# A change to a kernel

A Trainium2 kernel in Tile for eight cores. Each change is traced through the code before it is run; then its result is given, and at the end why.

## The inputs

From the reference program:

~~~python
kernel_name = 'mk_adj_preln_d4_adj_r2_f86ce2'
~~~

The reference program's inputs, by name, type and shape, before any split over the cores:

~~~text
x: bfloat16 [64, 128, 256]
adj: bfloat16 [64, 128, 128]
nodemask: bfloat16 [64, 128]
L0_gnn_Wqk: bfloat16 [256, 512]
L0_gnn_Wv: bfloat16 [256, 256]
L1_gnn_Wq_w: bfloat16 [256, 256]
L1_gnn_Wq_b: bfloat16 [256]
L1_gnn_Wk_w: bfloat16 [256, 256]
L1_gnn_Wk_b: bfloat16 [256]
L1_gnn_Wv_w: bfloat16 [256, 256]
L1_gnn_Wv_b: bfloat16 [256]
L2_gnn_w: bfloat16 [256, 256]
L2_gnn_a: bfloat16 [256]
L3_gnn_W1: bfloat16 [512, 256]
L3_gnn_b1: bfloat16 [512]
L3_gnn_gamma: bfloat16 [512]
L3_gnn_beta: bfloat16 [512]
L3_gnn_W2: bfloat16 [256, 512]
L3_gnn_b2: bfloat16 [256]
~~~

## The kernel

This version passes the check below. Parts that the changes do not touch are left out, as marked.

~~~python
import concourse.bass as bass
from concourse import mybir
from concourse.libnrt import CoreAddress, get_dma_mask_from_physical, logical_to_physical_core_id
ALL8 = ("core_a", "core_b", "hbm")
BF16 = mybir.dt.bfloat16
F32 = mybir.dt.float32
A = mybir.AluOpType
AF = mybir.ActivationFunctionType
EPS = 1e-5
G = 2
NG = 8 // G
D = 256
W = G * 128
HANDICAP = (0, 1600, 3700, 5700)
BONUS = {'dm': 700, 'nm0': 1500, 'ss0': 3000, 'var0': 700, 'var2': -1500, 'nm2': 3000, 'BDHT2': 700, 'mm_zz1TTxh1': -1500, 'gsum': -1500, 's23': -800, 'zz1': -3000, 'brep': 700, 'lk': 6000, 'h1': 700, 'nmu': 2300, 'ss1': 1500, 'nmean3': 700, 'ss3': -3000, 'mq': -1500, 'nm3': 3000, 'mm_rT2rT2rT2rT2w2Tw2T': 700, 'wa': 700, 'nmean0': -700, 'mm_z2': 3000, 'zz2': 1500, 'xh0': -1500, 'mhot0': 1500, 'mm_BDHT3': 1500, 'hT0': -1500}
def input_shard_spec():
    return {"x": (ALL8, None, None), "adj": (ALL8, None, None), "nodemask": (ALL8, None)}
def flat(t):
    return t[:].rearrange("p a b -> p (a b)")
class Bank:
    def __init__(self, shape, dt):
        self.shape, self.dt = shape, dt
        self.left, self.end, self.slot, self.tile = 0, 0.0, None, None
        self.last = {}
    def __getitem__(self, idx):
        return self.tile[idx]
class Op:
    def __init__(self, idx, alts, group):
        self.idx, self.alts, self.group = idx, alts, group
        self.preds, self.succs, self.banks = set(), [], []
        self.prio = self.ready = 0.0
        self.eng = self.start = self.end = None
class Plan:
    def __init__(self):
        self.ops, self.writer, self.readers, self.arrive, self.group = [], {}, {}, {}, 0
    def load(self, key, t):
        self.arrive[key] = t
    def add(self, alts, r=(), w=()):
        op = Op(len(self.ops), alts, self.group)
        key = w[0] if isinstance(w[0], tuple) else (w[0],)
        if isinstance(key[0], Bank):
            op.name = "mm_" + "".join(k[0] + (str(k[1]) if len(k) > 2 else "") for k in r if isinstance(k, tuple) and isinstance(k[0], str))
        else:
            op.name = key[0] + (str(key[1]) if len(key) > 2 else "")
        for k in r:
            b = k[0] if isinstance(k, tuple) else k
            if k in self.writer:
                op.preds.add(self.writer[k])
            elif k in self.arrive:
                op.ready = max(op.ready, self.arrive[k])
            else:
                raise KeyError(k)
            if isinstance(b, Bank) and b not in op.banks:
                op.banks.append(b)
        for k in w:
            b = k[0] if isinstance(k, tuple) else k
            if isinstance(b, Bank) and b not in op.banks:
                op.banks.append(b)
            if k in self.writer:
                op.preds.add(self.writer[k])
            self.writer[k] = op
        op.preds.discard(op)
        for b in op.banks:
            b.left += 1
        for p in op.preds:
            p.succs.append(op)
        self.ops.append(op)
        return op
    @staticmethod
    def cost(eng, c, rate=0.52):
        return c * rate if eng == "T" else c
    def order(self, filler):
# ... lines 73 to 82 left out
        def ready_on(op, e):
            t = op.ready
            for p in op.preds:
                t = max(t, p.end + LAG[p.eng + e])
            return t
        while avail:
# ... lines 89 to 135 left out
            for b in op.banks:
# ... lines 137 to 139 left out
                if b.left == 0:
                    held[b.slot], slots[b.slot] = False, b.end
            avail.remove(op)
            done.append(op)
# ... lines 144 to 148 left out
class PeClock:
    TICK, FIRST, ENTRY = 3413.33, 1900.0, 3060
    def __init__(self):
        self.cols = {}
    def tick(self, t):
        return int((t - self.FIRST + self.TICK) // self.TICK)
    def rate(self, k):
        if self.cols.get(k - 1, 0) < self.ENTRY:
            return 0.8333
        return 0.42 if self.cols.get(k - 2, 0) < self.ENTRY else 0.516
    def walk(self, t, cols, commit):
        while cols > 0:
# ... lines 161 to 171 left out
            if cols > 1e-6:
                t = edge + 1e-3
            else:
                break
        return t
    def peek(self, t, cols):
        return cols * self.rate(self.tick(t))
    def run(self, t, cols):
        return self.walk(t, cols, True)
    def fill(self, t0, t1):
        if t1 - t0 < 350 or not 3500 < t0 < FILL_UNTIL:
            return 0
        k = self.tick(t0)
        done = (t0 - (self.FIRST + (k - 1) * self.TICK)) / self.TICK
        if self.cols.get(k, 0) > self.ENTRY * 1.1 * done + 300:
            return 0
        return min(512, int((t1 - t0 - 200) / self.rate(k)) // 64 * 64)
LAG = {
    "TT": 0.0, "TV": 200.0, "TS": 200.0, "TP": 200.0,
    "VT": 165.0, "VV": 130.0, "VS": 135.0, "VP": 160.0,
    "ST": 180.0, "SV": 150.0, "SS": 150.0, "SP": 180.0,
    "PT": 120.0, "PV": 80.0, "PS": 85.0, "PP": 60.0,
}
SLACK = 700.0
FILL_UNTIL = 45000.0
LOAD = {'T': 1.0, 'V': 2.5, 'S': 1.82, 'P': 1.3}
LOOK = 100
def kernel(tc, ins, outs):
    nc = tc.nc
    out = outs[0]
    V, S, P, T = nc.vector, nc.scalar, nc.gpsimd, nc.tensor
    POOL, SP = mybir.EngineType.Pool, mybir.EngineType.SP
    with (
        tc.tile_pool(name="const", bufs=1) as cp,
        tc.tile_pool(name="work", bufs=1) as wp,
        tc.tile_pool(name="psum", bufs=1, space=bass.MemoryType.PSUM) as pp,
    ):
        S.preload_act_table_set("exp_and_others")
        plan = Plan()
        def bank(dt=F32, n=512):
            return Bank([128, n], dt)
        def ctile(shape, name, dt=BF16):
            return cp.tile(shape, dt, name=name)
        tiles = {}
        def wtile(g, shape, name, dt=BF16):
            if (g, name) not in tiles:
                tiles[g, name] = wp.tile(shape, dt, name=f"{name}_{g}")
            return tiles[g, name]
        def v_ps(n, ptr=0):
            return 65 + 1.042 * n + 60 * ptr
        def v_ps16(n):
            return 65 + 0.521 * n
        def v_fast(n, ptr=0):
            return 67 + 0.27 * n + 60 * ptr
        def v_tt(n):
            return 67 + 0.53 * n
        def a_ps(n, extra=0):
            return 52 + 0.835 * n + 93 * extra
        def a_sb(n, extra=0):
            return 94 + 0.835 * n + 93 * extra
        def p_z(n):
            return 315 + 0.83 * n
        def p_tt(n):
            return 145 + 1.87 * n
        VT = 70
        PT = 148
        xs, adjs = [], []
        for g in range(NG):
            xs.append(wtile(g, [128, G, D], "x0"))
        adj = ctile([128, 8, 128], "adj")
        clock = [1470.0]
        def arrived(key, nbytes):
            clock[0] += max(nbytes / 360.0, 50.0) + 15
            plan.load(key, clock[0] + 920)
        def load_group(g):
            nc.sync.dma_start(xs[g][:], ins["x"][g * G : (g + 1) * G].rearrange("g n d -> n g d"))
            arrived(("x0", g), G * 65536)
        def load_w(name, rows, cols):
            t = ctile([128, rows // 128, cols], "w_" + name)
            nc.sync.dma_start(t[:], ins[name][:, :].rearrange("(c p) n -> p c n", p=128))
            arrived(name, rows * cols * 2)
            return t
# ... lines 254 to 256 left out
        def load_row(name, n):
            t = rowbuf[:, used[0] : used[0] + n]
            nc.sync.dma_start(rowbuf[0:1, used[0] : used[0] + n], ins[name][:].rearrange("(o n) -> o n", o=1))
            used[0] += n
            arrived(name, 110000)
            return t
# ... lines 263 to 291 left out
        def mm(cols, calls, r, w):
            plan.add({"T": (cols, calls)}, r, w)
        def dve(cost, fn, r, w):
            plan.add({"V": (cost, fn)}, r, w)
        def act(cost, fn, r, w):
            plan.add({"S": (cost, fn)}, r, w)
        def pool(cost, fn, r, w):
            plan.add({"P": (cost, fn)}, r, w)
        def evac(dst, src, n, r, w, relu=False, bf=False):
            if relu:
                fv = lambda: V.tensor_scalar(dst(), src(), 0.0, None, A.max)
            else:
                fv = lambda: V.tensor_copy(dst(), src())
            fs = lambda: S.activation(dst(), src(), AF.Relu if relu else AF.Copy)
            plan.add({"V": (v_ps16(n) if bf else v_ps(n), fv), "S": (a_ps(n), fs)}, r, w)
        def tr(dst, src):
            T.matmul(dst, src, ident[: src.shape[0], : src.shape[0]], is_transpose=True)
        ident = ctile([128, 128], "ident")
        def mk_ident():
            P.memset(ident[:], 1.0)
            P.affine_select(
                out=ident[:], in_=ident[:], compare_op=A.is_equal, fill=0.0, base=0,
                pattern=[[-1, 128]], channel_multiplier=1,
            )
# ... lines 316 to 321 left out
        pool(800, lambda: P.memset(mhot[:], 0.0), [], ["mhot0"])
        def rep(src, n, rkey, name):
            t = ctile([128, n, 128], name)
            def f(e):
                def go():
                    for k in range(n):
                        e.tensor_copy(t[:, k, :], src[:, k : k + 1].to_broadcast([128, 128]))
                return go
            plan.add({"P": (240 * n, f(P)), "V": (200 * n, f(V))}, [rkey], [name])
            return t
# ... lines 332 to 334 left out
        def f():
            for _ in range(6):
                T.matmul(warm[:], dummy[:, 0:128], dummy[:], start=True, stop=True)
# ... lines 338 to 342 left out
                def f(h=h):
                    for a in (2 * h, 2 * h + 1):
                        for d in range(2):
                            tr(pt[:, a * 256 + d * 128 : a * 256 + (d + 1) * 128], wqk[:, d, a * 128 : (a + 1) * 128])
# ... lines 347 to 353 left out
            def f():
                for d in range(2):
                    for a in range(2):
                        T.matmul(pm[:, d * 256 : (d + 1) * 256], wqkT[:, a, d * 128 : (d + 1) * 128], wqkT[:, 2 + a, :], start=a == 0, stop=a == 1)
# ... lines 358 to 361 left out
            def f():
                for k in range(G):
                    V.tensor_scalar(mhot[:, :, k, k], pmk[:, 0:8].rearrange("p (g k) -> p g k", k=G)[:, :, k], 1.0 / 16.0, None, A.mult)
# ... lines 365 to 369 left out
            def f():
                for d in range(2):
                    for o in range(2):
                        T.matmul(pm[:, d * 256 : (d + 1) * 256], wq1[:, o, d * 128 : (d + 1) * 128], wk1[:, o, :], start=o == 0, stop=o == 1)
# ... lines 374 to 377 left out
            def f():
                for d in range(2):
                    for o in range(2):
                        tr(pt[:, d * 256 + o * 128 : d * 256 + (o + 1) * 128], wv1[:, o, d * 128 : (d + 1) * 128])
# ... lines 382 to 384 left out
            def f():
                for o in range(2):
                    T.matmul(pb[:, o : o + 1], bqr[:, o * 128 : (o + 1) * 128], ones[:, 0:1], start=True, stop=True)
# ... lines 388 to 391 left out
            def f():
                for o in range(2):
                    T.matmul(pb[:, 256:512], bqrep[:, o, :], wk1[:, o, :], start=o == 0, stop=o == 1)
# ... lines 395 to 397 left out
                {"V": (331, lambda: V.tensor_scalar(crow[:], pb[:, 256:512], 1.0 / 128.0, None, A.mult)),
                 "S": (266, lambda: S.activation(crow[:], pb[:, 256:512], AF.Copy, scale=1.0 / 128.0))},
# ... lines 400 to 402 left out
        def prep_l2():
            pa = bank()
            mm(256, lambda: T.matmul(pa[:, 0:256], ones[:, 0:128], ar, start=True, stop=True), ["ones", "L2_gnn_a"], [pa])
            wa = ctile([128, 2], "wa", F32)
            junk = ctile([128, 256], "junk_wa")
            for d in range(2):
                dve(
                    350,
                    lambda d=d: V.tensor_tensor_reduce(junk[:], w2[:, d, :], pa[:, 0:256], 1.0, 0.0, A.mult, A.add, wa[:, d : d + 1]),
                    [pa, "L2_gnn_w"], ["wa"],
                )
            return dict(warep=rep(wa, 2, "wa", "warep"))
        def prep_l3():
# ... lines 416 to 418 left out
                def f(d=d):
                    for h in range(4):
                        tr(pt[:, d * 512 + h * 128 : d * 512 + (h + 1) * 128], w31[:, h, d * 128 : (d + 1) * 128])
# ... lines 422 to 431 left out
            for o in range(2):
# ... lines 433 to 436 left out
                )
                dve(VT, lambda o=o: V.tensor_scalar(gsum[:, o : o + 1], gsum[:, o : o + 1], -1.0 / 512.0, None, A.mult), [("gsum", o)], [("gmean", o)])
                plan.add(
                    {"V": (263, lambda o=o: V.tensor_scalar(wgc[:, o, :], wg[:, o, :], gsum[:, o : o + 1], None, A.add)),
                     "S": (615, lambda o=o: S.activation(wgc[:, o, :], wg[:, o, :], AF.Identity, bias=gsum[:, o : o + 1]))},
                    [("gmean", o)], [("wgc", o)],
                )
            w2T = ctile([128, 4, 256], "w2T")
            pt2 = bank(BF16, 1024)
            for k in range(2):
                def f(k=k):
                    for h in (2 * k, 2 * k + 1):
                        for o in range(2):
                            tr(pt2[:, h * 256 + o * 128 : h * 256 + (o + 1) * 128], wgc[:, o, h * 128 : (h + 1) * 128])
                mm(512, f, [("wgc", 0), ("wgc", 1), "ident"], [(pt2, k)])
                evac(
                    lambda k=k: w2T[:, 2 * k : 2 * k + 2, :].rearrange("p a d -> p (a d)"),
                    lambda k=k: pt2[:, k * 512 : (k + 1) * 512], 512, [(pt2, k)], [("w2T", k)], bf=True,
# ... lines 455 to 462 left out
            def f():
                for hc in range(4):
                    T.matmul(pb1[:, hc : hc + 1], b1r[:, hc * 128 : (hc + 1) * 128], ones[:, 0:1], start=True, stop=True)
            mm(150, f, ["L3_gnn_b1", "ones"], [pb1])
            b1col = ctile([128, 4], "b1col", F32)
            dve(VT, lambda: V.tensor_copy(b1col[:], pb1[:, 0:4]), [pb1], ["b1col"])
            brep = rep(bsum, 2, "bsum", "brep")
            pbt = bank()
            def f():
                for o in range(2):
                    T.matmul(pbt[:, o * 128 : (o + 1) * 128], brep[:, o, :], ident[:], start=True, stop=True)
            mm(256, f, ["brep", "ident"], [pbt])
            betaB = ctile([128, 256], "betaB")
            evac(lambda: betaB[:], lambda: pbt[:, 0:256], 256, [pbt], ["betaB"])
            return dict(w1T=w1T, w2T=w2T, betaB=betaB, b1col=b1col)
        def normalize(g, L, x, xk, var, nmean, rk):
            rs = wtile(g, [128, G], f"rstd{L}", F32)
            nm = wtile(g, [128, G], f"nm{L}", F32)
            z = wtile(g, [128, G, D], f"z{L % 2}")
            pool(664, lambda: P.tensor_tensor(rs[:], var[:], mhalf[:], A.pow), [rk, "mhalf"], [("rs", L, g)])
            plan.add(
                {"P": (PT, lambda: P.tensor_tensor(nm[:], nmean[:], rs[:], A.mult)),
                 "V": (VT, lambda: V.tensor_tensor(nm[:], nmean[:], rs[:], A.mult))},
                [("rs", L, g)], [("nm", L, g)],
            )
            for i in range(G):
                a = lambda i=i: (z[:, i], x[:, i], rs[:, i : i + 1], nm[:, i : i + 1])
                def fp(a=a):
                    o, x_, r_, n_ = a()
                    P.tensor_scalar(o, x_, r_, n_, A.mult, A.add)
                def fv(a=a):
                    o, x_, r_, n_ = a()
                    V.tensor_scalar(o, x_, r_, n_, A.mult, A.add)
                def fs(a=a):
                    o, x_, r_, n_ = a()
                    S.activation(o, x_, AF.Identity, scale=r_, bias=n_)
                plan.add(
                    {"P": (p_z(D), fp), "V": (v_fast(D, 2), fv), "S": (a_sb(D, 2), fs)},
                    [xk(i), ("rs", L, g), ("nm", L, g)], [("z", L, g, i)],
                )
            return z
        def layernorm_first(g):
            x = xs[g]
            if g >= 2:
                s1 = wtile(g, [128, G], "s1_0", F32)
                s2 = wtile(g, [128, G], "s2_0", F32)
                jk = wtile(g, [128, D], "sqjunkS0")
                for i in range(G):
                    act(400, lambda i=i: S.activation(jk[:], x[:, i], AF.Copy, accum_out=s1[:, i : i + 1]), [("x0", g)], [("x", 0, g, i)])
                    act(
                        400, lambda i=i: S.activation(jk[:], x[:, i], AF.Square, scale=1.0 / 16.0, accum_out=s2[:, i : i + 1]),
                        [("x0", g)], [("s2", 0, g, i)],
                    )
                return layernorm(g, 0, x, s1, s2)
            st = wtile(g, [128, G, 6], "bnst", F32)
            mv = wtile(g, [128, G, 2], "mv", F32)
            for i in range(G):
                dve(335, lambda i=i: V.bn_stats(st[:, i], x[:, i]), [("x0", g)], [("st", g, i)])
                dve(75, lambda i=i: V.bn_aggr(mv[:, i], st[:, i]), [("st", g, i)], [("mv", g, i)])
            nmean = wtile(g, [128, G], "nmean0", F32)
            var = wtile(g, [128, G], "var0", F32)
            dve(
                2 * VT,
                lambda: (V.tensor_scalar(var[:], mv[:, :, 1], EPS, None, A.add), V.tensor_scalar(nmean[:], mv[:, :, 0], -1.0, None, A.mult)),
                [("mv", g, i) for i in range(G)], [("var", 0, g)],
            )
            return normalize(g, 0, x, lambda i: ("x0", g), var, nmean, ("var", 0, g))
        def layernorm(g, L, x, s1, s2):
            nmean = wtile(g, [128, G], f"nmean{L}", F32)
            q = wtile(g, [128, G], f"q{L}", F32)
            var = wtile(g, [128, G], f"var{L}", F32)
            ks1 = [("x", L, g, i) for i in range(G)]
            m2 = wtile(g, [128, G], f"m2_{L}", F32)
            def fp():
                P.tensor_tensor(m2[:], nmean[:], nmean[:], A.mult)
                P.tensor_scalar(q[:], m2[:], -1.0, EPS, A.mult, A.add)
            def fv():
                V.tensor_tensor(m2[:], nmean[:], nmean[:], A.mult)
                V.tensor_scalar(q[:], m2[:], -1.0, EPS, A.mult, A.add)
            plan.add(
                {"V": (VT, lambda: V.tensor_scalar(nmean[:], s1[:], -1.0 / D, None, A.mult)),
                 "P": (PT, lambda: P.tensor_scalar(nmean[:], s1[:], -1.0 / D, 1.0, A.mult, A.mult))},
                ks1, [("nmean", L, g)],
            )
            plan.add({"V": (2 * VT + 55, fv), "P": (2 * PT, fp)}, [("nmean", L, g)], [("q", L, g)])
            plan.add(
                {"V": (VT, lambda: V.tensor_tensor(var[:], q[:], s2[:], A.add)),
                 "P": (PT, lambda: P.tensor_tensor(var[:], q[:], s2[:], A.add))},
                [("q", L, g)] + [("s2", L, g, i) for i in range(G)], [("var", L, g)],
            )
            return normalize(g, L, x, lambda i: ("x", L, g, i), var, nmean, ("var", L, g))
        def residual(g, L, src, scale, x, xk, r):
            xn = wtile(g, [128, G, D], f"x{L}")
            s1 = wtile(g, [128, G], f"s1_{L}", F32)
            s2 = wtile(g, [128, G], f"s2_{L}", F32)
            for i in range(G):
                dve(
                    v_ps(D, 1) + 8,
                    lambda i=i: V.scalar_tensor_tensor(
                        xn[:, i], src(i), scale(i), x[:, i], A.mult, A.add, accum_out=s1[:, i : i + 1]
                    ),
                    r(i) + [xk(i)], [("x", L, g, i)],
                )
                jka = wtile(g, [128, D], f"sqjunkS{i}")
                jkv = wtile(g, [128, D], f"sqjunkV{i}")
                def fs(i=i, jk=jka):
                    S.activation(jk[:], xn[:, i], AF.Square, scale=1.0 / 16.0, accum_out=s2[:, i : i + 1])
                def fv(i=i, jk=jkv):
                    V.tensor_tensor_reduce(jk[:], xn[:, i], xn[:, i], 1.0 / 256.0, 0.0, A.mult, A.add, s2[:, i : i + 1])
                plan.add({"S": (a_sb(D, 1), fs), "V": (345, fv)}, [("x", L, g, i)], [("s2", L, g, i)])
            return xn, s1, s2
        def transposed_relu(g, L, z):
            pt = bank(BF16, 1024)
            for i in range(G):
                def f(i=i):
                    for c in range(2):
                        tr(pt[:, c * W + i * 128 : c * W + (i + 1) * 128], z[:, i, c * 128 : (c + 1) * 128])
                mm(256, f, [("z", L, g, i), "ident"], [(pt, i)])
            hT = wtile(g, [128, 2, W], f"hT{L % 2}")
            evac(lambda: flat(hT), lambda: pt[:, 0 : 2 * W], 2 * W, [(pt, i) for i in range(G)], [("hT", L, g)], relu=True, bf=True)
            return hT
        def proj_T(g, L, hT, m, mk, bias_row=None, bk=()):
            pg = bank()
            for e in range(2):
                def f(e=e):
                    o = pg[:, e * W : (e + 1) * W]
                    if bias_row is not None:
                        T.matmul(o, bias_row[:, e * 128 : (e + 1) * 128], ones[:, 0:W], start=True, stop=False)
                    for d in range(2):
                        T.matmul(o, m[:, d, e * 128 : (e + 1) * 128], hT[:, d, :], start=bias_row is None and d == 0, stop=d == 1)
                mm(2 * W + (W if bias_row is not None else 0), f, [("hT", L, g), mk, *bk], [(pg, e)])
            gT = wtile(g, [128, 2, W], f"gT{L}")
            evac(lambda: flat(gT), lambda: pg[:], 2 * W, [(pg, 0), (pg, 1)], [("gT", L, g)])
            return gT
        def values(g, L, hT, w, wk, bias_row=None, bk=()):
            pv = bank()
            for i in range(G):
                def f(i=i):
                    o = pv[:, i * D : (i + 1) * D]
                    if bias_row is not None:
                        T.matmul(o, ones[:, 0:128], bias_row, start=True, stop=False)
                    for d in range(2):
                        T.matmul(o, hT[:, d, i * 128 : (i + 1) * 128], w[:, d, :], start=bias_row is None and d == 0, stop=d == 1)
                mm(2 * D + (D if bias_row is not None else 0), f, [("hT", L, g), wk, *bk], [(pv, i)])
            return pv
        def values_sb(g, L, *args):
            pv = values(g, L, *args)
            vs = wtile(g, [128, G, D], "vs")
            evac(lambda: flat(vs), lambda: pv[:], G * D, [(pv, i) for i in range(G)], [("vs", L, g)])
            return vs
        def graph_structure():
            pt = bank(BF16, 1024)
            def f():
                for i in range(8):
                    tr(pt[:, i * 128 : (i + 1) * 128], adj[:, i, :])
            mm(1024, f, ["adj", "ident"], [pt])
            aT = ctile([128, 8, 128], "aT")
            H = ctile([128, 8, 128], "H")
            HT = ctile([128, 8, 128], "HT")
# ... lines 622 to 625 left out
            def f():
                for i in range(8):
                    T.matmul(pd[:, i : i + 1], HT[:, i, :], aT[:, i, 0:1], start=True, stop=True)
                    T.matmul(pd[:, 8 + i : 9 + i], H[:, i, :], ones[:, 0:1], start=True, stop=True)
                    T.matmul(pd[:, 16 + i : 17 + i], aT[:, i, :], ones[:, 0:1], start=True, stop=True)
            mm(24 * 35, f, ["H", "HT", "aT", "ones"], [(pd, "d")])
            dd = ctile([128, 24], "dd", F32)
            dm = ctile([128, 16], "dm", F32)
            dn = ctile([128, 16], "dn", F32)
            dve(85, lambda: V.tensor_copy(dd[:], pd[:, 0:24]), [(pd, "d")], ["dd"])
            dve(VT, lambda: V.tensor_scalar(dm[:], dd[:, 0:16], 1.2e-38, None, A.max), ["dd"], ["dm"])
            dve(165, lambda: V.reciprocal(dm[:], dm[:]), ["dm"], ["dr"])
            dve(80, lambda: V.scalar_tensor_tensor(dn[:], dd[:, 0:16], 0.0, dm[:], A.is_gt, A.mult), ["dr"], ["dn"])
            return aT, H, HT, dd, dn
        def hypergraph(g, H, HT, dn):
            dg = wtile(g, [128, G, 128], "dg")
            BDHT = wtile(g, [128, G, 128], "BDHT")
            p2 = bank()
            for i in range(G):
                n = g * G + i
                plan.add(
                    {"P": (340, lambda i=i, n=n: P.tensor_scalar(dg[:, i], ident[:], dn[:, n : n + 1], 1.0, A.mult, A.mult)),
                     "V": (163, lambda i=i, n=n: V.tensor_scalar(dg[:, i], ident[:], dn[:, n : n + 1], None, A.mult))},
                    ["dn", "ident"], [("dg", g, i)],
                )
                mm(128, lambda i=i, n=n: T.matmul(p2[:, i * 128 : (i + 1) * 128], H[:, n], dg[:, i], start=True, stop=True), [("dg", g, i), "H"], [(p2, i)])
                c = lambda i=i, n=n: (BDHT[:, i], p2[:, i * 128 : (i + 1) * 128], dn[:, 8 + n : 9 + n])
                def fs(c=c):
                    o, s_, p_ = c()
                    S.activation(o, s_, AF.Copy, scale=p_)
                def fv(c=c):
                    o, s_, p_ = c()
                    V.tensor_scalar(o, s_, p_, None, A.mult)
                plan.add({"S": (a_ps(128, 1), fs), "V": (v_ps(128, 1), fv)}, [(p2, i), "dn"], [("BDHT", g, i)])
            pu = bank()
            for i in range(G):
                n = g * G + i
                mm(128, lambda i=i, n=n: T.matmul(pu[:, i * 128 : (i + 1) * 128], HT[:, n], BDHT[:, i], start=True, stop=True), [("BDHT", g, i), "HT"], [(pu, i)])
            TT = wtile(g, [128, G, 128], "TT")
            evac(lambda: flat(TT), lambda: pu[:, 0:W], W, [(pu, i) for i in range(G)], [("TT", g)])
            return TT
        def layer0(g, z, aT, w):
            hT = transposed_relu(g, 0, z)
# ... lines 669 to 671 left out
                def f(i=i):
                    sl = slice(i * 128, (i + 1) * 128)
                    for d in range(2):
                        T.matmul(pS[:, sl], hT[:, d, sl], tT[:, d, sl], start=d == 0, stop=d == 1)
# ... lines 676 to 678 left out
            def f():
                for i in range(G):
                    T.matmul(pS[:, 256:384], mhot[:, g, i, :], prod[:, i, :], start=i == 0, stop=i == G - 1)
            mm(256, f, [("prod", g), "mhot"], [(pS, "w")])
            wr = wtile(g, [G, 128], "wr", F32)
            mx = wtile(g, [G, 1], "mx", F32)
            e = wtile(g, [128, 128], "e")
            pool(135, lambda: P.memset(e[:], 0.0), [], [("e0", g)])
            ssum = wtile(g, [G, 1], "ssum", F32)
            rsum = wtile(g, [G, 1], "rsum", F32)
            dgs = wtile(g, [128, G], "dgs")
            pool(30, lambda: P.memset(dgs[:], 0.0), [], [("dgs0", g)])
            dve(
                210,
                lambda: V.tensor_tensor_reduce(wr[:], pS[0:G, 256:384], masks[:, g, :], 1.0, -3e38, A.mult, A.max, mx[:, 0:1]),
                [(pS, "w"), "masks"], [("wr", g)],
            )
            dve(VT, lambda: V.tensor_scalar(mx[:], mx[:], -1.0, None, A.mult), [("wr", g)], [("mx", g)])
            act(390, lambda: S.activation(e[0:G, :], wr[:], AF.Exp, bias=mx[:, 0:1], accum_out=ssum[:, 0:1]), [("mx", g), ("wr", g), ("e0", g)], [("e", g)])
            dve(75, lambda: V.reciprocal(rsum[:], ssum[:]), [("e", g)], [("rsum", g)])
            dve(130, lambda: V.tensor_scalar(dgs[0:G, :], ident[0:G, 0:G], rsum[:, 0:1], None, A.mult), [("rsum", g), "ident", ("dgs0", g)], [("dgs", g)])
            mm(60, lambda: T.matmul(pS[:, 384 : 384 + G], e[:], dgs[:], start=True, stop=True), [("e", g), ("dgs", g)], [(pS, "p")])
            pv = values(g, 0, hT, wv0, "L0_gnn_Wv")
            return residual(
                g, 1, lambda i: pv[:, i * D : (i + 1) * D], lambda i: pS[:, 384 + i : 385 + i], xs[g],
                lambda i: ("x0", g), lambda i: [(pv, i), (pS, "p")],
            )
        def apply_attn(g, L, Em, vs, x, pd, num=None, xk=None):
            pO = bank()
            for i in range(G):
                mm(50, lambda i=i: T.matmul(pd[:, 256 + i : 257 + i], Em[:, i], ones[:, 0:1], start=True, stop=True), [("Em", L, g), "ones"], [(pd, "d", i)])
            for i in range(G):
                mm(D, lambda i=i: T.matmul(pO[:, i * D : (i + 1) * D], Em[:, i], vs[:, i], start=True, stop=True), [("Em", L, g), ("vs", L, g)], [(pO, i)])
            rd = wtile(g, [128, G], f"rd{L}", F32)
            dve(77, lambda: V.reciprocal(rd[:], pd[:, 256 : 256 + G]), [(pd, "d", i) for i in range(G)], [("rd0", L, g)])
            if num is not None:
                dve(VT, lambda: V.tensor_tensor(rd[:], rd[:], num, A.mult), [("rd0", L, g), "dd"], [("rd", L, g)])
            else:
                plan.writer[("rd", L, g)] = plan.writer[("rd0", L, g)]
            return residual(
                g, L + 1, lambda i: pO[:, i * D : (i + 1) * D], lambda i: rd[:, i : i + 1], x,
                xk or (lambda i: ("x", L, g, i)), lambda i: [(pO, i), ("rd", L, g)],
            )
        def mask(g, L, E, aT):
            Em = wtile(g, [128, G, 128], "Em")
            plan.add(
                {"V": (v_tt(W), lambda: V.tensor_tensor(Em[:], E[:], aT, A.mult)),
                 "P": (p_tt(W), lambda: P.tensor_tensor(Em[:], E[:], aT, A.mult))},
                [("E", L, g), "aT"], [("Em", L, g)],
            )
            return Em
        def layer1(g, aT, xss, w):
# ... lines 731 to 734 left out
            def f():
                for i in range(G):
                    sl = slice(i * 128, (i + 1) * 128)
                    for d in range(2):
                        T.matmul(pS[:, sl], hT[:, d, sl], gT[:, d, sl], start=d == 0, stop=d == 1)
            mm(2 * W, f, [("hT", 1, g), ("gT", 1, g)], [(pS, "S")])
            E = wtile(g, [128, G, 128], "E")
            act(a_ps(W), lambda: S.activation(flat(E), pS[:, 0:W], AF.Exp), [(pS, "S")], [("E", 1, g)])
            Em = mask(g, 1, E, aT)
            vs = values_sb(g, 1, hT, w["wv1T"], "wv1T", bvr, ["L1_gnn_Wv_b", "ones"])
            return apply_attn(g, 1, Em, vs, xss[0], pS)
        def layer2(g, aT, xss, w, arow):
# ... lines 747 to 749 left out
            def f():
                for d in range(2):
                    T.matmul(pA[:, 0:W], w["warep"][:, d, :], hT[:, d, :], start=d == 0, stop=False, skip_group_check=True)
                for i in range(G):
                    sl = slice(i * 128, (i + 1) * 128)
                    for d in range(2):
                        T.matmul(pA[:, sl], hT[:, d, sl], w["warep"][:, d, :], start=False, stop=d == 1, skip_group_check=True)
            mm(4 * W, f, [("hT", 2, g), "warep"], [(pA, "S")])
            th = wtile(g, [128, W], "tanh", F32)
            lk = wtile(g, [128, W], "lk", F32)
            E = wtile(g, [128, G, 128], "E")
            act(a_ps(W), lambda: S.activation(th[:], pA[:, 0:W], AF.Tanh, scale=0.125), [(pA, "S")], [("tanh", g)])
            dve(335, lambda: V.scalar_tensor_tensor(lk[:], th[:], 0.1, th[:], A.mult, A.max), [("tanh", g)], [("lk", g)])
            act(a_sb(W), lambda: S.activation(flat(E), lk[:], AF.Exp, scale=8.0), [("lk", g)], [("E", 2, g)])
            Em = mask(g, 2, E, aT)
            vs = values_sb(g, 2, hT, w2, "L2_gnn_w")
            return apply_attn(g, 2, Em, vs, xss[0], pA, arow)
        def layer3(g, xss, w, TT):
            x = xss[0]
            z = layernorm(g, 3, *xss)
            h = wtile(g, [128, G, D], "h")
            for i in range(G):
                plan.add(
                    {"V": (v_fast(D), lambda i=i: V.tensor_scalar(h[:, i], z[:, i], 0.0, None, A.max)),
                     "S": (a_sb(D), lambda i=i: S.activation(h[:, i], z[:, i], AF.Relu))},
                    [("z", 3, g, i)], [("h", g, i)],
                )
            xh = wtile(g, [128, G, D], "xh")
            for i in range(G):
                plan.add(
                    {"P": (p_tt(D), lambda i=i: P.tensor_tensor(xh[:, i], x[:, i], h[:, i], A.add)),
                     "V": (v_tt(D), lambda i=i: V.tensor_tensor(xh[:, i], x[:, i], h[:, i], A.add))},
                    [("h", g, i), ("x", 3, g, i)], [("xh", g, i)],
                )
            pT = bank()
            for i in range(G):
                def f(i=i):
                    for c in range(2):
                        T.matmul(pT[:, c * W + i * 128 : c * W + (i + 1) * 128], h[:, i, c * 128 : (c + 1) * 128], TT[:, i], start=True, stop=True)
                mm(256, f, [("h", g, i), ("TT", g)], [(pT, i)])
            th = wtile(g, [128, 2, W], "th")
            evac(lambda: flat(th), lambda: pT[:], 2 * W, [(pT, 0), (pT, 1)], [("th", g)])
            rT = wtile(g, [128, 4, W], "rT")
            for hh in range(2):
                for k in range(2):
                    hc = hh * 2 + k
                    pr = bank()
                    def f(hc=hc, k=k, pr=pr):
                        for d in range(2):
                            T.matmul(pr[:, k * W : (k + 1) * W], w["w1T"][:, d, hc * 128 : (hc + 1) * 128], th[:, d, :], start=d == 0, stop=d == 1)
                    mm(2 * W, f, [("th", g), ("w1T", 0), ("w1T", 1)], [(pr, k)])
                    a = lambda hc=hc, k=k, pr=pr: (rT[:, hc, :], pr[:, k * W : (k + 1) * W], w["b1col"][:, hc : hc + 1])
                    def fv(a=a):
                        o, p, b = a()
                        V.tensor_scalar(o, p, b, 0.0, A.add, A.max)
                    def fs(a=a):
                        o, p, b = a()
                        S.activation(o, p, AF.Relu, bias=b)
                    plan.add({"V": (v_ps(W, 1), fv), "S": (a_ps(W, 1), fs)}, [(pr, k), "b1col"], [("rT", g, hc)])
            rk = [("rT", g, hc) for hc in range(4)]
            pg, pgm = bank(), bank()
            def f():
                for i in range(G):
                    sl = slice(i * 128, (i + 1) * 128)
                    for hc in range(4):
                        T.matmul(pgm[:, i : i + 1], rT[:, hc, sl], ones[:, 0:1], start=hc == 0, stop=hc == 3)
            mm(4 * G * 30, f, rk + ["ones"], [(pgm, "m")])
            ss = wtile(g, [128, G], "ss", F32)
            for i in range(G):
                jg = wtile(g, [128, 128], f"jg{i}")
                def f(i=i):
                    sl = slice(i * 128, (i + 1) * 128)
                    for hc in range(4):
                        T.matmul(pg[:, 256 + i * 128 : 384 + i * 128], rT[:, hc, sl], rT[:, hc, sl], start=hc == 0, stop=hc == 3)
                mm(512, f, rk, [(pg, "q", i)])
                dve(
                    202,
                    lambda i=i, jg=jg: V.tensor_tensor_reduce(jg[:], pg[:, 256 + i * 128 : 384 + i * 128], ident[:], 1.0 / 512.0, EPS, A.mult, A.add, ss[:, i : i + 1]),
                    [(pg, "q", i), "ident"], [("ss", g, i)],
                )
            nmu = wtile(g, [128, G], "nmu", F32)
            mq = wtile(g, [128, G], "mq", F32)
            rv = wtile(g, [128, G], "rv", F32)
            rs = wtile(g, [128, G], "rstd4", F32)
            dve(
                VT, lambda: V.tensor_scalar(nmu[:], pgm[:, 0:G], 1.0 / 512.0, None, A.mult), [(pgm, "m")], [("nmu", g)]
            )
            dve(VT, lambda: V.scalar_tensor_tensor(mq[:], nmu[:], -1.0, nmu[:], A.mult, A.mult), [("nmu", g)], [("mq", g)])
            dve(VT, lambda: V.tensor_tensor(rv[:], ss[:], mq[:], A.add), [("mq", g)] + [("ss", g, i) for i in range(G)], [("rvar", g)])
            pool(664, lambda: P.tensor_tensor(rs[:], rv[:], mhalf[:], A.pow), [("rvar", g), "mhalf"], [("rs4", g)])
            zz = wtile(g, [128, G, D], "zz")
            for i in range(G):
                pz = bank()
                def f(i=i, pz=pz):
                    sl = slice(i * 128, (i + 1) * 128)
                    for hc in range(4):
                        T.matmul(pz[:, i * D : (i + 1) * D], rT[:, hc, sl], w["w2T"][:, hc, :], start=hc == 0, stop=hc == 3)
                mm(1024, f, rk + [("w2T", 0), ("w2T", 1)], [(pz, i)])
                dve(
                    v_ps(D, 1),
                    lambda i=i, pz=pz: V.scalar_tensor_tensor(zz[:, i], pz[:, i * D : (i + 1) * D], rs[:, i : i + 1], w["betaB"][:], A.mult, A.add),
                    [(pz, i), ("rs4", g), "betaB"], [("zz", g, i)],
                )
            o = wtile(g, [128, G, D], "o")
            py = bank()
            mm(G * D, lambda: T.matmul(py[:], ones[:, 0:128], b2x, start=True, stop=False, skip_group_check=True), ["ones", "L3_gnn_b2"], [(py, "b")])
            for i in range(G):
                y = lambda i=i: py[:, i * D : (i + 1) * D]
                if g < NG - 1:
                    def f(i=i, y=y):
                        T.matmul(y(), ident[:], xh[:, i], start=False, stop=False, skip_group_check=True)
                        T.matmul(y(), TT[:, i], zz[:, i], start=False, stop=True, skip_group_check=True)
                    mm(2 * D, f, [("zz", g, i), ("TT", g), "ident", ("xh", g, i), (py, "b")], [(py, i)])
                    evac(lambda i=i: o[:, i], lambda y=y: y(), D, [(py, i)], [("o", g, i)])
                else:
                    mm(D, lambda i=i, y=y: T.matmul(y(), TT[:, i], zz[:, i], start=False, stop=True, skip_group_check=True), [("zz", g, i), ("TT", g), (py, "b")], [(py, i)])
                    dve(v_ps(D), lambda i=i, y=y: V.tensor_tensor(o[:, i], y(), xh[:, i], A.add), [(py, i), ("xh", g, i)], [("o", g, i)])
            return o
        gath = ctile([128, 7, 8, D], "gath")
        def send(cc, g, i0, n):
            o = os_[g]
            a = g * G + i0
            for arm in tc.SwitchCoreId(engines=[POOL, SP], n=128):
                rank = arm.logical % 8
                if rank == 0:
                    if first[0]:
                        cc.wait_entry_barrier(synchronizes=[gath[:]])
                    nc.sync.dma_start(out[a : a + n].rearrange("g n d -> n g d"), o[:, i0 : i0 + n])
                    cc.wait_inc(cc.sems[NG + i0 if g == final else g], 7 * 8, acquire=[gath[:, :, a : a + n]])
                    for k in range(a, a + n):
                        nc.sync.dma_start(out_r[:, 1:8, k, :], gath[:, :, k])
                else:
                    tphys = logical_to_physical_core_id(arm.logical - rank, arm.node_id_4)
                    t = CoreAddress.from_physical(tphys)
                    mask_ = get_dma_mask_from_physical(int(arm) % 128, tphys)
                    bits = [b for b in range(16) if mask_ >> b & 1]
                    sel = bits[:8] if (rank % 2 or len(bits) < 16) else bits[8:]
                    cc.remote_dma(
                        gath[:, rank - 1, a : a + n],
                        o[:, i0 : i0 + n],
                        remote_sem=cc.sems[NG + i0 if g == final else g],
                        pid=t.pnc,
                        routing_id=t.rid,
                        dma_engine_mask=sum(1 << b for b in sel),
                    )
            first[0] = False
        out_r = out[:].rearrange("(r g) n d -> n r g d", r=8)
        first = [True]
        plan.group = 0
        p0 = prep_l0()
        os_ = []
        preps = None
        zs, gs = [], []
        for g in range(NG):
            plan.group = g
            zs.append(layernorm_first(g))
        plan.group = 0
        aTs, H, HT, dd, dn = graph_structure()
        for g in range(NG):
            plan.group = g
            aT = aTs[:, g * G : (g + 1) * G, :]
            arow = dd[:, 16 + g * G : 16 + (g + 1) * G]
            TT = hypergraph(g, H, HT, dn)
            xss = layer0(g, zs[g], aT, p0)
# ... lines 914 to 916 left out
            xss = layer2(g, aT, xss, preps[1], arow)
            os_.append(layer3(g, xss, preps[2], TT))
        def filler(b, cols):
            T.matmul(b[:, 0:cols], dummy[:, 0:128], dummy[:, 0:cols], start=True, stop=True)
# ... lines 921 to 930 left out
        with tc.collective(replica_groups=[list(range(8))], shared_outs=[gath[:]], sems=NG + G) as cc:
            with tc.manual_schedule():
                for op in order:
                    while sends and op.start > sends[0][0]:
                        send(cc, *sends.pop(0)[1:])
                    for b in op.banks:
                        if b.tile is None:
                            b.tile = pp.tile(b.shape, b.dt, name=f"bank{b.slot}")
# ... lines 939 to 942 left out
~~~

## The check

Each version is built for the chip and then run in the instruction-level simulator with its race detector on. The run must end, and the outputs must be finite and agree with the reference within bounds. A version can fail by a data race, a semaphore race, a deadlock, NaN or inf, wrong values, a read of memory that it has not written, or a refusal by the build. The simulator fills memory that was never written with NaN and refuses most reads of bytes that still belong to an earlier tile. Tile gives a tile its slot at its first write; tiles of one tag take their slots in the order in which the code first writes them, while other ready work may be reordered; a deadlock over slots is found when the kernel is built.

## Change 1, to the kernel above

~~~diff
--- before.py
+++ after.py
@@ -190,7 +190,7 @@
     "TT": 0.0, "TV": 200.0, "TS": 200.0, "TP": 200.0,
     "VT": 165.0, "VV": 130.0, "VS": 135.0, "VP": 160.0,
     "ST": 180.0, "SV": 150.0, "SS": 150.0, "SP": 180.0,
-    "PT": 120.0, "PV": 80.0, "PS": 85.0, "PP": 60.0,
+    "PT": 120.0, "PV": 80.0, "PS": 85.0, "PP": 104.0,
 }
 SLACK = 700.0
 FILL_UNTIL = 45000.0
@@ -475,30 +475,16 @@
             betaB = ctile([128, 256], "betaB")
             evac(lambda: betaB[:], lambda: pbt[:, 0:256], 256, [pbt], ["betaB"])
             return dict(w1T=w1T, w2T=w2T, betaB=betaB, b1col=b1col)
-        def normalize(g, L, x, xk, var, nmean, rk):
+        def normalize(g, L, x, xk, var, nmean, rk, nk):
             rs = wtile(g, [128, G], f"rstd{L}", F32)
-            nm = wtile(g, [128, G], f"nm{L}", F32)
             z = wtile(g, [128, G, D], f"z{L % 2}")
             pool(664, lambda: P.tensor_tensor(rs[:], var[:], mhalf[:], A.pow), [rk, "mhalf"], [("rs", L, g)])
-            plan.add(
-                {"P": (PT, lambda: P.tensor_tensor(nm[:], nmean[:], rs[:], A.mult)),
-                 "V": (VT, lambda: V.tensor_tensor(nm[:], nmean[:], rs[:], A.mult))},
-                [("rs", L, g)], [("nm", L, g)],
-            )
-            for i in range(G):
-                a = lambda i=i: (z[:, i], x[:, i], rs[:, i : i + 1], nm[:, i : i + 1])
-                def fp(a=a):
-                    o, x_, r_, n_ = a()
-                    P.tensor_scalar(o, x_, r_, n_, A.mult, A.add)
-                def fv(a=a):
-                    o, x_, r_, n_ = a()
-                    V.tensor_scalar(o, x_, r_, n_, A.mult, A.add)
-                def fs(a=a):
-                    o, x_, r_, n_ = a()
-                    S.activation(o, x_, AF.Identity, scale=r_, bias=n_)
+            for i in range(G):
+                def f(e, i=i):
+                    return lambda: e.tensor_scalar(z[:, i], x[:, i], nmean[:, i : i + 1], rs[:, i : i + 1], A.add, A.mult)
                 plan.add(
-                    {"P": (p_z(D), fp), "V": (v_fast(D, 2), fv), "S": (a_sb(D, 2), fs)},
-                    [xk(i), ("rs", L, g), ("nm", L, g)], [("z", L, g, i)],
+                    {"P": (p_z(D), f(P)), "V": (v_fast(D, 2), f(V))},
+                    [xk(i), ("rs", L, g), nk], [("z", L, g, i)],
                 )
             return z
         def layernorm_first(g):
@@ -526,32 +512,24 @@
                 lambda: (V.tensor_scalar(var[:], mv[:, :, 1], EPS, None, A.add), V.tensor_scalar(nmean[:], mv[:, :, 0], -1.0, None, A.mult)),
                 [("mv", g, i) for i in range(G)], [("var", 0, g)],
             )
-            return normalize(g, 0, x, lambda i: ("x0", g), var, nmean, ("var", 0, g))
+            return normalize(g, 0, x, lambda i: ("x0", g), var, nmean, ("var", 0, g), ("var", 0, g))
         def layernorm(g, L, x, s1, s2):
             nmean = wtile(g, [128, G], f"nmean{L}", F32)
             q = wtile(g, [128, G], f"q{L}", F32)
             var = wtile(g, [128, G], f"var{L}", F32)
             ks1 = [("x", L, g, i) for i in range(G)]
-            m2 = wtile(g, [128, G], f"m2_{L}", F32)
-            def fp():
-                P.tensor_tensor(m2[:], nmean[:], nmean[:], A.mult)
-                P.tensor_scalar(q[:], m2[:], -1.0, EPS, A.mult, A.add)
-            def fv():
-                V.tensor_tensor(m2[:], nmean[:], nmean[:], A.mult)
-                V.tensor_scalar(q[:], m2[:], -1.0, EPS, A.mult, A.add)
             plan.add(
                 {"V": (VT, lambda: V.tensor_scalar(nmean[:], s1[:], -1.0 / D, None, A.mult)),
                  "P": (PT, lambda: P.tensor_scalar(nmean[:], s1[:], -1.0 / D, 1.0, A.mult, A.mult))},
                 ks1, [("nmean", L, g)],
             )
-            plan.add({"V": (2 * VT + 55, fv), "P": (2 * PT, fp)}, [("nmean", L, g)], [("q", L, g)])
-            plan.add(
-                {"V": (VT, lambda: V.tensor_tensor(var[:], q[:], s2[:], A.add)),
-                 "P": (PT, lambda: P.tensor_tensor(var[:], q[:], s2[:], A.add))},
+            dve(VT, lambda: V.scalar_tensor_tensor(q[:], s1[:], -1.0 / (D * D), s1[:], A.mult, A.mult), ks1, [("q", L, g)])
+            dve(
+                VT, lambda: V.scalar_tensor_tensor(var[:], s2[:], EPS, q[:], A.add, A.add),
                 [("q", L, g)] + [("s2", L, g, i) for i in range(G)], [("var", L, g)],
             )
-            return normalize(g, L, x, lambda i: ("x", L, g, i), var, nmean, ("var", L, g))
-        def residual(g, L, src, scale, x, xk, r):
+            return normalize(g, L, x, lambda i: ("x", L, g, i), var, nmean, ("var", L, g), ("nmean", L, g))
+        def residual(g, L, src, scale, x, xk, r, op=A.mult):
             xn = wtile(g, [128, G, D], f"x{L}")
             s1 = wtile(g, [128, G], f"s1_{L}", F32)
             s2 = wtile(g, [128, G], f"s2_{L}", F32)
@@ -559,7 +537,7 @@
                 dve(
                     v_ps(D, 1) + 8,
                     lambda i=i: V.scalar_tensor_tensor(
-                        xn[:, i], src(i), scale(i), x[:, i], A.mult, A.add, accum_out=s1[:, i : i + 1]
+                        xn[:, i], src(i), scale(i), x[:, i], op, A.add, accum_out=s1[:, i : i + 1]
                     ),
                     r(i) + [xk(i)], [("x", L, g, i)],
                 )
@@ -685,7 +663,6 @@
             e = wtile(g, [128, 128], "e")
             pool(135, lambda: P.memset(e[:], 0.0), [], [("e0", g)])
             ssum = wtile(g, [G, 1], "ssum", F32)
-            rsum = wtile(g, [G, 1], "rsum", F32)
             dgs = wtile(g, [128, G], "dgs")
             pool(30, lambda: P.memset(dgs[:], 0.0), [], [("dgs0", g)])
             dve(
@@ -695,8 +672,7 @@
             )
             dve(VT, lambda: V.tensor_scalar(mx[:], mx[:], -1.0, None, A.mult), [("wr", g)], [("mx", g)])
             act(390, lambda: S.activation(e[0:G, :], wr[:], AF.Exp, bias=mx[:, 0:1], accum_out=ssum[:, 0:1]), [("mx", g), ("wr", g), ("e0", g)], [("e", g)])
-            dve(75, lambda: V.reciprocal(rsum[:], ssum[:]), [("e", g)], [("rsum", g)])
-            dve(130, lambda: V.tensor_scalar(dgs[0:G, :], ident[0:G, 0:G], rsum[:, 0:1], None, A.mult), [("rsum", g), "ident", ("dgs0", g)], [("dgs", g)])
+            dve(130, lambda: V.tensor_scalar(dgs[0:G, :], ident[0:G, 0:G], ssum[:, 0:1], None, A.divide), [("e", g), "ident", ("dgs0", g)], [("dgs", g)])
             mm(60, lambda: T.matmul(pS[:, 384 : 384 + G], e[:], dgs[:], start=True, stop=True), [("e", g), ("dgs", g)], [(pS, "p")])
             pv = values(g, 0, hT, wv0, "L0_gnn_Wv")
             return residual(
@@ -709,15 +685,15 @@
                 mm(50, lambda i=i: T.matmul(pd[:, 256 + i : 257 + i], Em[:, i], ones[:, 0:1], start=True, stop=True), [("Em", L, g), "ones"], [(pd, "d", i)])
             for i in range(G):
                 mm(D, lambda i=i: T.matmul(pO[:, i * D : (i + 1) * D], Em[:, i], vs[:, i], start=True, stop=True), [("Em", L, g), ("vs", L, g)], [(pO, i)])
-            rd = wtile(g, [128, G], f"rd{L}", F32)
-            dve(77, lambda: V.reciprocal(rd[:], pd[:, 256 : 256 + G]), [(pd, "d", i) for i in range(G)], [("rd0", L, g)])
             if num is not None:
-                dve(VT, lambda: V.tensor_tensor(rd[:], rd[:], num, A.mult), [("rd0", L, g), "dd"], [("rd", L, g)])
+                rd = wtile(g, [128, G], f"rd{L}", F32)
+                dve(VT + 8, lambda: V.tensor_tensor(rd[:], num, pd[:, 256 : 256 + G], A.divide), [(pd, "d", i) for i in range(G)] + ["dd"], [("rd", L, g)])
+                scale, sk, op = lambda i: rd[:, i : i + 1], lambda i: ("rd", L, g), A.mult
             else:
-                plan.writer[("rd", L, g)] = plan.writer[("rd0", L, g)]
+                scale, sk, op = lambda i: pd[:, 256 + i : 257 + i], lambda i: (pd, "d", i), A.divide
             return residual(
-                g, L + 1, lambda i: pO[:, i * D : (i + 1) * D], lambda i: rd[:, i : i + 1], x,
-                xk or (lambda i: ("x", L, g, i)), lambda i: [(pO, i), ("rd", L, g)],
+                g, L + 1, lambda i: pO[:, i * D : (i + 1) * D], scale, x,
+                xk or (lambda i: ("x", L, g, i)), lambda i: [(pO, i), sk(i)], op,
             )
         def mask(g, L, E, aT):
             Em = wtile(g, [128, G, 128], "Em")
@@ -773,13 +749,6 @@
                     {"V": (v_fast(D), lambda i=i: V.tensor_scalar(h[:, i], z[:, i], 0.0, None, A.max)),
                      "S": (a_sb(D), lambda i=i: S.activation(h[:, i], z[:, i], AF.Relu))},
                     [("z", 3, g, i)], [("h", g, i)],
-                )
-            xh = wtile(g, [128, G, D], "xh")
-            for i in range(G):
-                plan.add(
-                    {"P": (p_tt(D), lambda i=i: P.tensor_tensor(xh[:, i], x[:, i], h[:, i], A.add)),
-                     "V": (v_tt(D), lambda i=i: V.tensor_tensor(xh[:, i], x[:, i], h[:, i], A.add))},
-                    [("h", g, i), ("x", 3, g, i)], [("xh", g, i)],
                 )
             pT = bank()
             for i in range(G):
@@ -827,14 +796,10 @@
                     lambda i=i, jg=jg: V.tensor_tensor_reduce(jg[:], pg[:, 256 + i * 128 : 384 + i * 128], ident[:], 1.0 / 512.0, EPS, A.mult, A.add, ss[:, i : i + 1]),
                     [(pg, "q", i), "ident"], [("ss", g, i)],
                 )
-            nmu = wtile(g, [128, G], "nmu", F32)
             mq = wtile(g, [128, G], "mq", F32)
             rv = wtile(g, [128, G], "rv", F32)
             rs = wtile(g, [128, G], "rstd4", F32)
-            dve(
-                VT, lambda: V.tensor_scalar(nmu[:], pgm[:, 0:G], 1.0 / 512.0, None, A.mult), [(pgm, "m")], [("nmu", g)]
-            )
-            dve(VT, lambda: V.scalar_tensor_tensor(mq[:], nmu[:], -1.0, nmu[:], A.mult, A.mult), [("nmu", g)], [("mq", g)])
+            dve(VT, lambda: V.scalar_tensor_tensor(mq[:], pgm[:, 0:G], -1.0 / (512 * 512), pgm[:, 0:G], A.mult, A.mult), [(pgm, "m")], [("mq", g)])
             dve(VT, lambda: V.tensor_tensor(rv[:], ss[:], mq[:], A.add), [("mq", g)] + [("ss", g, i) for i in range(G)], [("rvar", g)])
             pool(664, lambda: P.tensor_tensor(rs[:], rv[:], mhalf[:], A.pow), [("rvar", g), "mhalf"], [("rs4", g)])
             zz = wtile(g, [128, G, D], "zz")
@@ -855,15 +820,12 @@
             mm(G * D, lambda: T.matmul(py[:], ones[:, 0:128], b2x, start=True, stop=False, skip_group_check=True), ["ones", "L3_gnn_b2"], [(py, "b")])
             for i in range(G):
                 y = lambda i=i: py[:, i * D : (i + 1) * D]
-                if g < NG - 1:
-                    def f(i=i, y=y):
-                        T.matmul(y(), ident[:], xh[:, i], start=False, stop=False, skip_group_check=True)
-                        T.matmul(y(), TT[:, i], zz[:, i], start=False, stop=True, skip_group_check=True)
-                    mm(2 * D, f, [("zz", g, i), ("TT", g), "ident", ("xh", g, i), (py, "b")], [(py, i)])
-                    evac(lambda i=i: o[:, i], lambda y=y: y(), D, [(py, i)], [("o", g, i)])
-                else:
-                    mm(D, lambda i=i, y=y: T.matmul(y(), TT[:, i], zz[:, i], start=False, stop=True, skip_group_check=True), [("zz", g, i), ("TT", g), (py, "b")], [(py, i)])
-                    dve(v_ps(D), lambda i=i, y=y: V.tensor_tensor(o[:, i], y(), xh[:, i], A.add), [(py, i), ("xh", g, i)], [("o", g, i)])
+                def f(i=i, y=y):
+                    T.matmul(y(), ident[:], x[:, i], start=False, stop=False, skip_group_check=True)
+                    T.matmul(y(), ident[:], h[:, i], start=False, stop=False, skip_group_check=True)
+                mm(2 * D, f, ["ident", ("x", 3, g, i), ("h", g, i), (py, "b")], [(py, "xh", i)])
+                mm(D, lambda i=i, y=y: T.matmul(y(), TT[:, i], zz[:, i], start=False, stop=True, skip_group_check=True), [("zz", g, i), ("TT", g), (py, "xh", i)], [(py, i)])
+                evac(lambda i=i: o[:, i], lambda y=y: y(), D, [(py, i)], [("o", g, i)])
             return o
         gath = ctile([128, 7, 8, D], "gath")
         def send(cc, g, i0, n):
~~~

### Trace

1. The hunks, in the diff's order.
   - LAG "PP" goes from 60 to 104.
   - `normalize` loses `nm` and the S alternative, takes `nk`, and writes z from `nmean` and `rs`.
   - `layernorm_first` passes `("var", 0, g)` as `nk`.
   - `layernorm` drops m2, computes q from s1 and var from s2 on Vector, and passes `("nmean", L, g)`.
   - `residual` takes `op`.
   - layer0 drops `rsum`; dgs is a divide by `ssum`.
   - `apply_attn` keeps `rd` only when `num` is given; otherwise the scale is a PSUM column of `pd` with `A.divide`.
   - layer3 drops xh and `nmu`; mq reads `pgm` directly; py receives x and h through two identity matmuls under the key `(py, "xh", i)`.

2. LAG. It is used in `t = max(t, p.end + LAG[p.eng + e])`, which is a time estimate. It can change the emitted order but it removes no dependency. The body of `order` is partly left out and is not guessed at.

3. `normalize`. Old: x·rs + nmean·rs. New: (x + nmean)·rs, with A.add then A.mult. The algebra is equal. Is `nmean` written first on each path? For g = 0 and 1 at L = 0, one op writes both var and nmean under `("var", 0, g)`. For g = 2 and 3, and for all later layers, `("nmean", L, g)` is added to the plan before `normalize` is called, so no KeyError arises. Both pointer scalars are F32, as the one dtype register for pointer scalars requires. In the instruction that writes z, Pool touches only the SBUF tiles z, x, nmean and rs. The name `nm` has no reader left in the printed lines.

4. `layernorm`. With D = 256, q = s1·(−1/65536)·s1 = −mean². The s2 from S is the sum of (x/16)², which is the sum of x²/256; the Vector alternative gives the same. var = (s2 + EPS) + q. That equals the old q + s2, where the old q was −mean² + EPS. The tiles s1, s2 and q are SBUF F32, [128, 2]. ks1 lists both halves, so both columns of s1 are written before q. The reader of q waits on `("q", L, g)`. The values agree.

5. dgs. Does the divide produce the diagonal of 1/ssum? in0 is `ident[0:2, 0:2]` and the scalar is `ssum[:, 0:1]` on partitions 0..1. Row 0 gives 1/ssum0 and 0/ssum0; row 1 gives 0 and 1/ssum1. The accumulator of Exp after subtracting the row maximum contains an exp near 1, so ssum is positive. The key `("e", g)` is written by the activation that fills ssum. No read of rsum remains printed.

6. `apply_attn`, L = 1, `num` is None. For i = 0 the new instruction takes in0 = `pO[:, 0:256]`, pointer scalar `pd[:, 256:257]`, and in1 = `x[:, 0]` in SBUF. Is this two PSUM tensor inputs? The Trainium skill's PSUM page limits a VectorE instruction to one tensor input from PSUM and says pointer scalars do not count. pO is the only tensor input from PSUM, so the form is within the rule. The result is (pO / d) + x, equal to pO·(1/d) + x. Column 256 is written by the matmul keyed `(pd, "d", 0)`, which is in the read list through `sk(i)`. For i = 1 the same holds with column 257. The bank's `left` count includes the new reader, because `add` walks r, so the bank is not released early.

7. `apply_attn`, L = 2. `V.tensor_tensor(rd[:], num, pd[:, 256:258], A.divide)`: num is `dd[:, 16+2g : 18+2g]` in SBUF F32, and pd is the one PSUM tensor. The order is num / d, matching the old num·(1/d). The keys list both `(pd, "d", i)` and "dd". The residual then multiplies by rd. This is legal and equal.

8. Layer3, py. Matmul "b" has start=True over 512 fp32 columns, one full bank, and sets every column's bit. For i = 0, columns 0..255 then take ident·x[:, 0], ident·h[:, 0] and TT·zz, all with start=False, so they accumulate. For i = 1, columns 256..511 do the same. No further start=True lands in py. The keys chain (py, "b"), (py, "xh", i), (py, i), and matmuls complete in program order. Who wrote x and h? `("x", 3, g, i)` comes from the residual at L + 1 = 3 and `("h", g, i)` from the relu. Tiles "x3" and "h" are separate per g and have no later writer printed. The last group now uses the same path, and `evac` reads only PSUM. The sum b2 + x + h + TT·zz is kept.

9. Layer3, mq. The old code first copied pgm/512 into the SBUF tile nmu, then squared it from SBUF. The new line is `V.scalar_tensor_tensor(mq[:], pgm[:, 0:G], -1.0 / (512 * 512), pgm[:, 0:G], A.mult, A.mult)`. The arithmetic intended is −(sum/512)², which is correct. Where do the operands live? `pgm` comes from `bank()` and hence from `pp`, whose space is PSUM. Both in0 and in1 are tensor inputs [128, 2] from it; the scalar is an immediate. The pointer-scalar exception of step 6 does not cover in1.

10. The consequence under the same rule. The Trainium skill's PSUM page says that, given two PSUM tensor inputs, trn2 reads the second as zeros and reports no error. Then mq = 0 and rv = mean square + EPS, with no mean² removed. rT is a relu output, so its mean is not near zero; for a half-normal shape the mean square is 0.5 and mean² about 0.16, leaving rs about 18% small. The line runs once per group, g = 0 to 3, on every schedule. The remaining question is where the breach is met. The check builds for the chip before simulating, and a build that enforces operand rules meets it there. If the build lets it through and the simulator models the zeros, the values are wrong; if neither models the rule, the numbers come out right. The Trainium skill does not say which.

11. Remaining places. The removed S alternative of z and the removed P/V alternatives leave each op at least one engine. The hidden scheduler's bank choice cannot be traced. Memory use falls: nm, m2, rsum, xh, nmu and rd1 go and no new tile arrives.

12. Weighing. The reordered algebra, the divides and the py accumulation all close. The one fault is certain on every schedule: two PSUM tensor inputs in the mq instruction. The forecast is that the build refuses that operand pair first. Wrong values are the next possibility, and a pass remains possible if nothing in the check enforces the rule.

Verdict before the run: the build refuses it (chance of passing: 38 in 100).

### Result

The version was refused by the build.

~~~text
AssertionError: scalar_tensor_tensor: in0 and in1 cannot both be in PSUM; an instruction reads at most one non-scalar input from PSUM (copy one to SBUF first)
~~~

## Trying a fix

Steps 9 and 10 found this fault: the refused `scalar_tensor_tensor` is the `mq` line, whose in0 and in1 are both `pgm[:, 0:G]` in PSUM. One operand must come from SBUF, so the scaled copy `nmu` returns; no other printed line pairs two PSUM tensors.

~~~diff
--- before.py
+++ after.py
@@ -797,8 +797,10 @@
                     [(pg, "q", i), "ident"], [("ss", g, i)],
                 )
+            nmu = wtile(g, [128, G], "nmu", F32)
             mq = wtile(g, [128, G], "mq", F32)
             rv = wtile(g, [128, G], "rv", F32)
             rs = wtile(g, [128, G], "rstd4", F32)
-            dve(VT, lambda: V.scalar_tensor_tensor(mq[:], pgm[:, 0:G], -1.0 / (512 * 512), pgm[:, 0:G], A.mult, A.mult), [(pgm, "m")], [("mq", g)])
+            dve(VT, lambda: V.tensor_scalar(nmu[:], pgm[:, 0:G], 1.0 / 512.0, None, A.mult), [(pgm, "m")], [("nmu", g)])
+            dve(VT, lambda: V.scalar_tensor_tensor(mq[:], nmu[:], -1.0, nmu[:], A.mult, A.mult), [("nmu", g)], [("mq", g)])
             dve(VT, lambda: V.tensor_tensor(rv[:], ss[:], mq[:], A.add), [("mq", g)] + [("ss", g, i) for i in range(G)], [("rvar", g)])
             pool(664, lambda: P.tensor_tensor(rs[:], rv[:], mhalf[:], A.pow), [("rvar", g), "mhalf"], [("rs4", g)])
~~~

`nmu` is read once from PSUM and `mq` then squares it from SBUF, so the refused pair is gone and mq is again −(sum/512)². The tile adds 8 bytes per partition before padding for each group, a sum the original kernel held. A second fault may have been hidden, above all in the divides with a PSUM operand or in the order of the left-out planner. Neither shows a fault in the printed lines, so a pass is likely. Chance of passing: 85 in 100.

The patched version stopped with an error in the simulator.

~~~text
concourse.bass_interp.WorkerFailure: Worker process crashed during simulation: 1 (exit code 1), 2 (exit code 1), 3 (exit code 1), 4 (exit code 1), 5 (exit code 1), 6 (exit code 1), 7 (exit code 1), 8 (exit code 1)
Worker 1 raised NotImplementedError: DVE TensorScalarPtr wait:S[Activation_88]>=16 out=[dt.bfloat16@dgs_0_196_set:[[2, 2], [1, 2]]] in=[dt.bfloat16@ident_144_set:[[128, 2], [1, 2]], dt.float32@ssum_0_195_set:[[1, 2], [1, 1]]] op0=AluOpType.divide reverse0=False op1=AluOpType.bypass reverse1=False apply_transpose=False is_tensor_scalar_addr=False is_scalar_tensor_tensor=False is_tensor_tensor_scan=False negate_second_output=False  update:S[DVE_88]++1 layer=timed_kernel: divide has no VectorE implementation on trn2 (neuron-cc rejects it); use GpSimd
(The other workers' errors are in this exception's `raised`, and on stderr.)
~~~

### A second try, on top of the first

The first cause held: the build no longer refuses `mq`, and a fault that the refusal hid now shows. Worker 1 stops at a VectorE tensor-scalar with out `dgs_0`, in `ident`, scalar `ssum_0` and op0 divide, which has no VectorE implementation on trn2. Change 1 set this off by replacing reciprocal and multiply with `A.divide` in the `dgs` line. The same slip stands twice in `apply_attn`: the `rd` line with `num`, and `op = A.divide` passed to `residual` without it. GpSimd, which the message offers, cannot read the `pd` and `pO` operands of those two in PSUM. A repair needs every Vector divide replaced. `V.reciprocal` followed by a multiply, used at all three before change 1, serves them alike, while the other merged operations stay.

~~~diff
--- before.py
+++ after.py
@@ -673,5 +673,7 @@
             dve(VT, lambda: V.tensor_scalar(mx[:], mx[:], -1.0, None, A.mult), [("wr", g)], [("mx", g)])
             act(390, lambda: S.activation(e[0:G, :], wr[:], AF.Exp, bias=mx[:, 0:1], accum_out=ssum[:, 0:1]), [("mx", g), ("wr", g), ("e0", g)], [("e", g)])
-            dve(130, lambda: V.tensor_scalar(dgs[0:G, :], ident[0:G, 0:G], ssum[:, 0:1], None, A.divide), [("e", g), "ident", ("dgs0", g)], [("dgs", g)])
+            rsum = wtile(g, [G, 1], "rsum", F32)
+            dve(75, lambda: V.reciprocal(rsum[:], ssum[:]), [("e", g)], [("rsum", g)])
+            dve(130, lambda: V.tensor_scalar(dgs[0:G, :], ident[0:G, 0:G], rsum[:, 0:1], None, A.mult), [("rsum", g), "ident", ("dgs0", g)], [("dgs", g)])
             mm(60, lambda: T.matmul(pS[:, 384 : 384 + G], e[:], dgs[:], start=True, stop=True), [("e", g), ("dgs", g)], [(pS, "p")])
             pv = values(g, 0, hT, wv0, "L0_gnn_Wv")
@@ -686,13 +688,13 @@
             for i in range(G):
                 mm(D, lambda i=i: T.matmul(pO[:, i * D : (i + 1) * D], Em[:, i], vs[:, i], start=True, stop=True), [("Em", L, g), ("vs", L, g)], [(pO, i)])
+            rd = wtile(g, [128, G], f"rd{L}", F32)
+            dve(77, lambda: V.reciprocal(rd[:], pd[:, 256 : 256 + G]), [(pd, "d", i) for i in range(G)], [("rd0", L, g)])
             if num is not None:
-                rd = wtile(g, [128, G], f"rd{L}", F32)
-                dve(VT + 8, lambda: V.tensor_tensor(rd[:], num, pd[:, 256 : 256 + G], A.divide), [(pd, "d", i) for i in range(G)] + ["dd"], [("rd", L, g)])
-                scale, sk, op = lambda i: rd[:, i : i + 1], lambda i: ("rd", L, g), A.mult
+                dve(VT, lambda: V.tensor_tensor(rd[:], rd[:], num, A.mult), [("rd0", L, g), "dd"], [("rd", L, g)])
             else:
-                scale, sk, op = lambda i: pd[:, 256 + i : 257 + i], lambda i: (pd, "d", i), A.divide
+                plan.writer[("rd", L, g)] = plan.writer[("rd0", L, g)]
             return residual(
-                g, L + 1, lambda i: pO[:, i * D : (i + 1) * D], scale, x,
-                xk or (lambda i: ("x", L, g, i)), lambda i: [(pO, i), sk(i)], op,
+                g, L + 1, lambda i: pO[:, i * D : (i + 1) * D], lambda i: rd[:, i : i + 1], x,
+                xk or (lambda i: ("x", L, g, i)), lambda i: [(pO, i), ("rd", L, g)],
             )
         def mask(g, L, E, aT):
~~~

No printed line issues `A.divide` any more, and the reciprocals are the forms the original kernel ran, with their keys. The small tiles `rsum` and `rd1` return, still within the original kernel's space. What remains of change 1 is multiplies, adds and two identity matmuls per half of `py`, which the trace finds sound. The planner's left-out lines may order the new mix differently, and a third unsupported form may still hide. Both are less likely than a pass. Chance of passing: 88 in 100.

The patched version passed the check.

The patched version passes, so both faults are gone for the check; it was not run on a chip. The patch cures them and gives up the squared read of `pgm` and the three divides. The new `normalize`, `q`, `var` and `py` forms stay, and `residual` keeps an `op` that no call sets. The new LAG figure and the shorter engine lists for z, `q` and `var` stay as well, which the second try's list of what remains leaves out. The first forecast's "Neither shows a fault in the printed lines" is false: the `A.divide` lines are printed.

## Why change 1 failed

The PSUM page of the Trainium skill allows a VectorE instruction one tensor input from PSUM, and naming the same bytes twice still makes two. Before the change, `nmu` kept the rule by bringing the sum into SBUF.

A second rule was hidden behind the refusal: the simulator has no VectorE divide for trn2, in any operand placement. `V.reciprocal` and a multiply had kept all three places clear of it.

On a chip. The build refuses this version, so no program exists and nothing reaches a chip.

The trace in hindsight. The forecast was right about the build, and by the real cause. Step 9 decided it, by tracing `pgm` to PSUM and refusing the pointer-scalar exception to in1.

The trace missed a second fault. Steps 5 to 7 checked the divides for algebra, keys and operand placement, but not whether VectorE has the operation. Step 7's "This is legal and equal" is therefore false in its first half, and so is step 12's count in "The one fault is certain on every schedule". Step 12 is false too where it says that the divides close. The results that steps 5 and 6 give for their divides are never computed, because VectorE cannot run them.

Also false, in step 10: "for a half-normal shape the mean square is 0.5 and mean² about 0.16". Those values belong to a rectified normal; a half-normal has 1 and about 0.64. The verdict does not rest on it.

The result settles step 10's doubt whether the build enforces the operand rule. The patched version keeps the forms of steps 3, 4 and 8 and passes, which bears those steps out.

To carry over. When a change removes a small copy out of PSUM and lets a Vector instruction read the bank directly, check where every tensor input of that instruction lives. A square written with one PSUM tile as both in0 and in1 counts as two, while a pointer scalar does not count. When a change brings in a new ALU operation, such as a divide for a reciprocal and a multiply, check also that the engine has it: equal algebra does not show that, and a build refusal can hide it.
